# A change to a kernel

A Trainium2 kernel in raw Bass. Each change is traced through the code before it is run; then its result is given, and at the end why.

## The inputs

The reference program's inputs, by name, type and shape:

~~~text
x: float32 [32, 32, 256]
ctx_1024: float32 [32, 257, 256]
mask_BxSxS_ik0: int32 [32, 32, 32]
mask_BxS2_if0: int32 [32, 257]
L0_xattn_Wq1: float32 [256, 512]
L0_xattn_Wk1: float32 [256, 512]
L0_xattn_Wv1: float32 [256, 512]
L0_xattn_Wk2: float32 [256, 512]
L0_xattn_Wv2: float32 [256, 512]
L0_xattn_Wo: float32 [512, 256]
L0_xattn_bo: float32 [256]
L0_attn_Wq: float32 [256, 256]
L0_attn_bq: float32 [256]
L0_attn_Wk: float32 [256, 256]
L0_attn_bk: float32 [256]
L0_attn_Wv: float32 [256, 256]
L0_attn_bv: float32 [256]
L0_attn_Wg: float32 [256, 256]
L0_attn_bg: float32 [256]
L0_attn_gamma: float32 [16]
L0_ffn_gate_w: float32 [8, 256]
L0_ffn_gate_b: float32 [8]
L0_ffn_w1: float32 [8, 256, 1024]
L0_ffn_b1: float32 [8, 1024]
L0_ffn_w2: float32 [8, 1024, 256]
L0_ffn_b2: float32 [8, 256]
L0_ffn_sw1: float32 [256, 1024]
L0_ffn_sb1: float32 [1024]
L0_ffn_sw2: float32 [1024, 256]
L0_ffn_sb2: float32 [256]
L1_xattn_sa_w: float32 [6, 4, 256, 256]
L1_xattn_sa_b: float32 [6, 4, 256]
L1_xattn_ca_w: float32 [6, 4, 256, 256]
L1_xattn_ca_b: float32 [6, 4, 256]
L1_xattn_ln_g: float32 [6, 3, 256]
L1_xattn_ln_b: float32 [6, 3, 256]
L1_xattn_w1: float32 [6, 256, 1024]
L1_xattn_b1: float32 [6, 1024]
L1_xattn_w2: float32 [6, 1024, 256]
L1_xattn_b2: float32 [6, 256]
L1_attn_Wqkv: float32 [256, 768]
L1_attn_Wo: float32 [256, 256]
L1_attn_bo: float32 [256]
L1_ffn_g1: float32 [256]
L1_ffn_be1: float32 [256]
L1_ffn_mix_w: float32 [256, 256]
L1_ffn_mix_b: float32 [256]
L1_ffn_g2: float32 [256]
L1_ffn_be2: float32 [256]
L1_ffn_router_w: float32 [256, 8]
L1_ffn_w1: float32 [8, 256, 1024]
L1_ffn_b1: float32 [8, 1024]
L1_ffn_w2: float32 [8, 1024, 256]
L1_ffn_b2: float32 [8, 256]
L2_xattn_Wk: float32 [256, 256]
L2_xattn_bk: float32 [256]
L2_xattn_Wv: float32 [256, 256]
L2_xattn_bv: float32 [256]
L2_xattn_Wq: float32 [256, 256]
L2_xattn_bq: float32 [256]
L2_xattn_Woff: float32 [80, 256]
L2_xattn_boff: float32 [80]
L2_xattn_Wo: float32 [256, 256]
L2_xattn_bo: float32 [256]
L2_attn_proj_mat: float32 [16, 128]
L2_attn_Wq: float32 [256, 256]
L2_attn_bq: float32 [256]
L2_attn_Wk: float32 [256, 256]
L2_attn_bk: float32 [256]
L2_attn_Wv: float32 [256, 256]
L2_attn_bv: float32 [256]
L2_attn_Wo: float32 [256, 256]
L2_attn_bo: float32 [256]
L2_ffn_w_gate: int32 [768, 256]
L2_ffn_w_up: int32 [768, 256]
L2_ffn_w_down: int32 [256, 768]
L3_xattn_Wq: float32 [256, 256]
L3_xattn_bq: float32 [256]
L3_xattn_Wkv: float32 [512, 256]
L3_xattn_bkv: float32 [512]
L3_xattn_q_gamma: float32 [16]
L3_xattn_q_beta: float32 [16]
L3_xattn_k_gamma: float32 [16]
L3_xattn_k_beta: float32 [16]
L3_xattn_Wproj: float32 [256, 256]
L3_xattn_bproj: float32 [256]
L3_attn_a_logit: float32 [256]
L3_attn_W_dx: float32 [272, 256]
L3_attn_b_dx: float32 [256]
L3_attn_W_x: float32 [272, 256]
L3_attn_b_x: float32 [256]
L3_attn_W_gx: float32 [256, 256]
L3_attn_b_gx: float32 [256]
L3_attn_W_ga: float32 [256, 256]
L3_attn_b_ga: float32 [256]
L3_attn_W_o: float32 [256, 256]
L3_attn_b_o: float32 [256]
L3_ffn_Wq: float32 [256, 256]
L3_ffn_bq: float32 [256]
L3_ffn_Wk: float32 [256, 256]
L3_ffn_bk: float32 [256]
L3_ffn_Wv: float32 [256, 256]
L3_ffn_bv: float32 [256]
L3_ffn_Wp: float32 [256, 256]
L3_ffn_bp: float32 [256]
L3_ffn_Wr: float32 [15, 256]
L3_ffn_br: float32 [15]
L3_ffn_Ws: float32 [2, 256]
L3_ffn_bs: float32 [2]
L3_ffn_temperature: float32 [16, 1, 1]
L3_ffn_query_embedding: float32 [16, 1, 16]
~~~

## The kernel

This version passes the check below. Parts that the changes do not touch are left out, as marked.

~~~python
from contextlib import ExitStack
import numpy as np
import concourse.bass as bass
from concourse import mybir
F32 = mybir.dt.float32
I32 = mybir.dt.int32
ALU = mybir.AluOpType
ACT = mybir.ActivationFunctionType
AX = mybir.AxisListType
P = 128
NB = 32
LQ = 32
LK = 257
D = 256
DC = D // P
GB = P // LQ
NG = NB // GB
CT = GB * LK
VT = -(-CT // P)
# ... lines 20 to 22 left out
NL = 6
# ... lines 24 to 81 left out
    at, out = 0, {}
# ... lines 83 to 105 left out
def signals(st, nc, tag, names):
    made = {n: st.enter_context(nc.semaphore(f"{tag}_{n}")) for n in names.split()}
    return made, list(made.values())
def end_round(nc, handles):
    nums = sorted(h.num for h in handles)
    at = 0
# ... lines 112 to 116 left out
        at = end + 1
# ... lines 118 to 120 left out
    def link(ins, behind=0):
        count[0] += 1
        ins.then_inc(sem, 1)
        if count[0] > behind:
            eng.wait_ge(sem, count[0] - behind)
# ... lines 126 to 133 left out
def power(E, pool, s, n, out, x, add, exponent="minus_half"):
    pool.wait_ge(s["var_ready"], n + 1)
    E.nc.gpsimd.tensor_scalar(out, x, add, None, ALU.add).then_inc(s["added_eps"], 1)
# ... lines 137 to 140 left out
    E.nc.gpsimd.tensor_tensor(out, out, e, ALU.pow).then_inc(s["power_ready"], 1)
# ... lines 142 to 145 left out
    E.nc.all_engine_barrier(sem_only=True)
def send_for(E, name, pairs):
    if name not in E.loads:
        E.loads[name] = (E.st.enter_context(E.nc.semaphore(f"{name}_weights")), len(pairs))
# ... lines 150 to 153 left out
def fill(E, tag, pairs):
    nc = E.nc
    with ExitStack() as st:
        s, handles = signals(st, nc, tag + "_fill", "filled")
        with nc.Block(no_gpsimd_drain=True) as block:
            @block.vector
            def _(dve):
                for ap, value in pairs:
                    nc.vector.memset(ap, value).then_inc(s["filled"], 1)
                dve.wait_ge(s["filled"], len(pairs))
        end_round(nc, handles)
def joint_attention(E, tag, wq, wk, wv, wo, own_w, rows):
    nc, ps = E.nc, E.ps
# ... lines 167 to 171 left out
    SCORE, TURN, HEAD, JOB = 0, 2, 4, 5
    JB = 8 - JOB
    first = [("n", 0, "act"), ("q", 0, "dve"), ("k1", 0, "act")]
    for K in range(2):
        first += [("K", (K, m), "act") for m in range(M)] + [("V", (K, c), "dve") for c in range(2)] + [("rest", K, "dve")]
    order = {-1: [first]}
    for it in range(T + 2):
# ... lines 179 to 198 left out
        s, handles = signals(st, nc, tag, "n_ready job_done evac_dve evac_act scores_done max_ready exp_done transposed copied_dve copied_act "
                             "pv_done heads_ready turned attn_copied x_done ctx0 ctx1 zeroed dve_step var_ready added_eps power_ready")
        def sb(name, shape):
            return st.enter_context(nc.sbuf_tensor(f"{tag}_{name}", shape, F32))
        n_sb, stats, nT, ytmp = sb("n", [P, D]), sb("stats", [P, 9]), sb("nT", [P, DC, P]), sb("ytmp", [P, D])
        qT, KT = sb("qT", [P, 2, M, P]), sb("KT", [P, 2, GB, M, KS])
        V, rest = sb("V", [P, 3, 2, 8 * dh]), sb("rest", [P, 3, 8 * dh])
        probs, pT = sb("probs", [P, 2, 2, dh + KS]), sb("pT", [P, 2, 2, 3, P])
        negmax, sums, heads, attnT = sb("negmax", [P, 2, 2]), sb("sums", [P, 2, 2]), sb("heads", [P, 2, 2, dh]), sb("attnT", [P, 2, M, P])
# ... lines 208 to 364 left out
                    v.tensor_reduce(negmax[:, K % 2], ps[:, SCORE:SCORE + 2, 0:KS], AX.X, ALU.max, negate=True).then_inc(s["max_ready"], 1)
                def copy_transposed(K):
                    dve.wait_ge(s["transposed"], K + 1)
                    if K >= 2:
                        dve.wait_ge(s["pv_done"], K - 1)
                    v.tensor_copy(pT[:, K % 2, 1].rearrange("p c t -> p (c t)"), ps[:, TURN + 1, 0:3 * P]).then_inc(s["copied_dve"], 1)
# ... lines 371 to 436 left out
                def copy_transposed(K):
                    act.wait_ge(s["transposed"], K + 1)
                    if K >= 2:
                        act.wait_ge(s["pv_done"], K - 1)
                    nc.scalar.copy(pT[:, K % 2, 0].rearrange("p c t -> p (c t)"), ps[:, TURN, 0:3 * P]).then_inc(s["copied_act"], 1)
# ... lines 442 to 462 left out
    nc, ps = E.nc, E.ps
    U = DC * GB
    ROUND = 2
    KC = 3
    PV, JOB = 4, 5
# ... lines 468 to 482 left out
        s, handles = signals(st, nc, tag, "n_ready job_done evac_dve evac_act scores_done max_ready exp_done "
                             "transposed copied_dve copied_act pv_done pv_used heads_ready y_ready x_done spread_ready shares_done "
                             "ctx1 ctx0 dve_step act_step norm_sq logs rstd_ready keys_ready var_ready added_eps power_ready zeroed")
        def sb(name, shape):
            return st.enter_context(nc.sbuf_tensor(f"{tag}_{name}", shape, F32))
        n_sb, stats, nT, qT = sb("n", [P, D]), sb("stats", [P, 9]), sb("nT", [P, DC, P]), sb("qT", [P, DC, P])
        qblk = sb("qblk", [P, 2, DC, GB, 2 * LQ])
        KT, V = sb("KT", [P, 2, DC, CT]), sb("V", [P, 2, VT, D])
        probs, pT = sb("probs", [P, GB, 2, KC * P]), sb("pT", [P, 2, KC, 2 * P])
        negmax = sb("negmax", [P, 2, 2])
        blend, attnT, ytmp = sb("blend", [P, GB, LQ]), sb("attnT", [P, DC, P]), sb("ytmp", [P, D])
        totals, spread = sb("totals", [P, 2, 2, GB]), sb("spread", [P, 2, GB, LQ])
# ... lines 495 to 676 left out
                        v.tensor_reduce(negmax[:, K % 2], ps[:, 0:2, 0:LK], AX.X, ALU.max, negate=True).then_inc(s["max_ready"], 1)
# ... lines 678 to 682 left out
                            last = v.tensor_tensor(spread[:, t], E.c("pick").unsqueeze(1).to_broadcast([P, GB, LQ]), r[:, t].unsqueeze(2).to_broadcast([P, GB, LQ]), ALU.mult)
                        last.then_inc(s["spread_ready"], 1)
                    def copy_transposed(K):
                        dve.wait_ge(s["transposed"], K + 1)
                        if K >= 2:
                            dve.wait_ge(s["pv_done"], K - 1)
                        v.tensor_copy(pT[:, K % 2, :, P:2 * P], ps[:, 3, 0:KC * P].rearrange("p (c t) -> p c t", c=KC)).then_inc(s["copied_dve"], 1)
# ... lines 690 to 697 left out
                        link(v.tensor_scalar(blend[:], both[:, :, 0], E.c("pairmask")[:, 0:1], None, ALU.mult))
                        link(v.scalar_tensor_tensor(blend[:], both[:, :, 1], E.c("pairmask")[:, 1:2], blend[:], ALU.mult, ALU.add))
                        v.tensor_tensor(at, ps[:, PV, D:D + P].rearrange("p (j q) -> p j q", j=GB), blend[:], ALU.mult).then_inc(s["heads_ready"], 1)
# ... lines 701 to 795 left out
def self_attention(E, tag, w, rows, bq=None, bk=None, rope=None, unit_norm=False, query_scale=None,
                   decay=None, gate_bias=None, heads_gate=None, source=None, finish="residual"):
    nc, ps = E.nc, E.ps
# ... lines 799 to 802 left out
        s, handles = signals(st, nc, tag, "n_ready nT_psum nT_ready qk_psum qk_sb v_psum v_ready gate_ready rot_psum squared norm_psum "
                             "qblk_ready scores_done rows_ready shifted exp_done pT_ready pv_done pv_used heads_ready "
                             "attn_ready y_ready dve_step logs rstd_ready var_ready added_eps power_ready")
        def sb(name, shape):
            return st.enter_context(nc.sbuf_tensor(f"{tag}_{name}", [P, ROUND] + shape, F32))
        n_sb, stats, nT = sb("n", [D]), sb("stats", [9]), sb("nT", [DC, P])
        attnT = nT
        qk, v_sb, probs = sb("qk", [4, P]), sb("v", [GB, D]), sb("probs", [16, LQ])
        ytmp = v_sb[:, :, 0]
        tmp, big = sb("tmp", [4, P]), sb("sums", [16])
        pT = tmp.rearrange("p g a b -> p g (a b)")
# ... lines 814 to 816 left out
        own = st.enter_context(nc.sbuf_tensor(f"{tag}_own", [P, DC * GB, 2, LQ], F32))
# ... lines 818 to 954 left out
                        v.tensor_tensor(pr, S, big[:, gi].unsqueeze(2).to_broadcast([P, 16, LQ]), ALU.subtract).then_inc(s["shifted"], 1)
# ... lines 956 to 969 left out
                        v.tensor_reduce(attnT[:, gi].rearrange("p c (j q) -> p (c j) q", q=LQ), own[:].rearrange("p a h q -> p a q h"), AX.X, ALU.add).then_inc(s["heads_ready"], 1)
# ... lines 971 to 989 left out
                            v.tensor_copy(lg[:, 32:49], lg[:, 0:17]).then_inc(s["shifted"], 1)
# ... lines 991 to 1057 left out
def feature_major(E, tag, nT, pre=None, gating=None, extra_bias=None, route=None):
    nc, ps = E.nc, E.ps
    with ExitStack() as st:
        s, handles = signals(st, nc, tag, "n_ready nT_psum nT_ready n1T_psum n1T_ready mix_done logits_done act_in act_out comb_ready combT_psum "
                             "combT_ready b2_done chosen ranked placed dve_step var_ready added_eps power_ready")
# ... lines 1063 to 1067 left out
        if gating:
            gw, gb, kind, comb, b2 = gating
            sc, eq, one1, one2, both, t8, where = (st.enter_context(nc.sbuf_tensor(f"{tag}_{n}", [P, NG, NE], F32)) for n in ("sc", "eq", "one1", "one2", "both", "t8", "where"))
# ... lines 1071 to 1243 left out
def mlp_block(E, s, bufs, nT, steps, chunks, func, glu=False, loads=(), norm=None):
    nc, ps = E.nc, E.ps
# ... lines 1246 to 1330 left out
                    link(v.tensor_tensor(h, h, row("b2"), ALU.add))
# ... lines 1332 to 1357 left out
MLP_SIGNALS = "up_done hid_ready sil_ready down_done added load_a load_b dve_step var_ready added_eps power_ready"
# ... lines 1359 to 1362 left out
    sb = lambda name, shape, dt=F32: st.enter_context(E.nc.sbuf_tensor(f"{tag}_{name}", [P] + shape, dt))
# ... lines 1364 to 1367 left out
def sparse_mixture(E, tag, w12, b1, r, func, nT, shared=None):
# ... lines 1369 to 1373 left out
    WB = len(halves)
    with ExitStack() as st:
        s, handles = signals(st, nc, tag, "rows_0 rows_1 w1_0 w1_1 w1_2 w2_0 w2_1 w2_2 xT_psum xT_ready up_done hid_ready down_done y_ready y_stored_0 y_stored_1 dve_step added")
        def sb(name, shape):
            return st.enter_context(nc.sbuf_tensor(f"{tag}_{name}", [P] + shape, F32))
# ... lines 1379 to 1381 left out
        with nc.Block(no_gpsimd_drain=True) as block:
# ... lines 1383 to 1411 left out
            def _(pe):
                mm, tr = nc.tensor.matmul, nc.tensor.transpose
# ... lines 1414 to 1459 left out
            def _(act):
                for n in range(N):
                    if n >= 2:
                        act.wait_ge(s["down_done"], n - 1)
                    for h in range(2):
                        act.wait_ge(s["up_done"], 2 * n + h + 1)
                        for i in range(4):
                            m = 4 * h + i
                            bias = E.cols[:, r.shared_b1 + m:r.shared_b1 + m + 1] if n < T else b1_sb[:, (n - T) % WB, m:m + 1]
# ... lines 1469 to 1506 left out
                        nc.gpsimd.indirect_dma_start(picked[:, k, g], None, E.sorted_out.rearrange("b p d -> (b p) d"), bass.IndirectOffsetOnAxis(ap=r.place[:, k, g:g + 1], axis=0)).then_inc(r.gathered[g], 16)
# ... lines 1508 to 1516 stand in the diff
        return ("V", i, "dve")
    UNIT_JOBS = [
        [("S0", None, "act"), k_job(0), v_job(0), k_job(1), v_job(1)],
        [("n", None, "act"), ("S1q", None, "dve"), k_job(2), ("S1k", None, "act"), k_job(3)],
        [("q", None, "act"), k_job(4), ("Y", None, "dve")],
# ... lines 1522 to 1531 stand in the diff
    ca_wq, ca_wk, ca_wv, ca_wo = four(E.wA)
    dm_w1, dm_w2 = E.wB[:, 0:2 * FF].rearrange("p (c n) -> p c n", c=DC), E.wB[:, 2 * FF:4 * FF].rearrange("p (c n) -> p c n", c=FC)
# ... lines 1534 to 1549 stand in the diff
        floor = sb("floor", [1])
# ... lines 1551 to 1557 stand in the diff
            return (dst, layer_of(name, layer).rearrange("l a (c p) n -> (l p) a c n", p=P)[:, i])
        def cols_from(name, layer, lo, hi, dst):
            return (dst, layer_of(name, layer).rearrange("l p n -> (l p) n")[:, lo:hi])
        def rows_from(name, layer, lo, hi, dst):
            return (dst, layer_of(name, layer)[:, lo:hi].rearrange("l r d -> l (r d)").partition_broadcast(P).rearrange("p l (r d) -> p (l r) d", d=D))
        def loads_of(layer):
            return {
                "w_sa_qk": [weight_from("sa_w", layer, 0, sa_wq), weight_from("sa_w", layer, 1, sa_wk), cols_from("sa_cols", layer, 0, 4, sa_cols[:])],
                "w_sa_v": [weight_from("sa_w", layer, 2, sa_wv)],
# ... lines 1567 to 1573 stand in the diff
                         cols_from("mlp_cols", layer, 0, 8, dm_cols[:]), rows_from("mlp_rows", layer, 0, 3, E.rB[:, 0:3])],
# ... lines 1575 to 1581 stand in the diff
            first_ca = next(i for i, p in enumerate(steps) if p["ca"] is not None)
            c1, c2 = (1, 2) if carry else (0, 0)
            jobs, at = [], {}
# ... lines 1585 to 1591 stand in the diff
                e = jobs[n][4]
                return "evac_" + e, sum(j[4] == e for j in jobs[:n + 1])
# ... lines 1594 to 1600 left out
            def need(eng, name, n):
                if n > 0:
                    eng.wait_ge(s[name], n)
            def need_evacuated(eng, step, kind, arg=None):
                eng.wait_ge(s[evac_count(at[step, kind, arg])[0]], evac_count(at[step, kind, arg])[1])
            def ca_unit(it):
                if it < 0:
                    return (it, 7, (it % U) // GB, it % GB) if carry and it >= -2 else None
                if it >= N * U or steps[it // U]["ca"] is None:
                    return None
                return it - first_ca * U, steps[it // U]["ca"], it % U // GB, it % GB
# ... lines 1612 to 1634 left out
            with nc.Block(no_gpsimd_drain=True) as blk:
                @blk.sync
                def _(sp):
                    def send(name):
                        for dst, src in loads[name]:
                            sp.dma_start(dst, src).then_inc(s[name], 16)
                    for step, parts in enumerate(steps):
# ... lines 1642 to 1648 stand in the diff
                            send("w_ca_o")
                            sp.wait_ge(s["h_dm"], 1)
                            send("w_dm")
                        if step == step5 and "w_sa_qk" in loads:
# ... lines 1653 to 1655 left out
                            sp.wait_ge(s["job_done"], at[step, "S2", None] + 1)
                            send("w_sa_v")
                            sp.wait_ge(s["h_sa"], order_of("sa", step))
                            send("w_sa_o")
                        if step == step6 and "w_ca_q" in loads:
                            need_evacuated(sp, step, "q")
# ... lines 1662 to 1668 stand in the diff
                    for par in range(2):
                        need(sp, f"ctx{par}", 16 * ctx_count(par, N))
                @blk.tensor
                def _(pe):
                    mm, tr = nc.tensor.matmul, nc.tensor.transpose
                    def job(n, step, u, kind, arg, engine):
                        o = ps[:, RING + n % RB]
                        tile = steps[step][PART[kind]]
                        if n >= RB:
                            pe.wait_ge(s[evac_count(n - RB)[0]], evac_count(n - RB)[1])
# ... lines 1679 to 1695 left out
                        elif kind == "K":
                            m, j = arg
                            if arg == (0, 0):
                                need(pe, f"ctx{tile % 2}", 16 * ctx_count(tile % 2, step))
                                need_weights(pe, "w_ca_k", step, step7)
# ... lines 1701 to 1711 stand in the diff
                            for c in range(DC):
                                last = mm(o[:, 0:D], attnT[:, c], ca_wo[:, c], start=c == 0, stop=c == DC - 1)
# ... lines 1714 to 1723 left out
                        elif kind == "S6":
                            need_evacuated(pe, step, "S2")
                            pe.wait_ge(s["pT_ready"], order_of("sa", step))
# ... lines 1727 to 1748 left out
                        last.then_inc(s["job_done"], 1)
                    def scores(it, k, tile, cc, j):
# ... lines 1751 to 1754 left out
                        for r in (0, 2, 1, 3):
                            rows, half = slice(32 * r, 32 * (r + 1)), slice(64 * (r % 2), 64 * (r % 2 + 1))
                            last = mm(ps[half, r // 2, 0:LK], qblk[rows, tile % 2, cc, j], KT[rows, tile % 2, cc, j * LK:(j + 1) * LK], start=True, stop=True)
# ... lines 1758 to 1784 stand in the diff
                            scores(it, *ca_unit(it))
                        if ca_unit(it - 1):
# ... lines 1787 to 1792 left out
                def _(dve):
# ... lines 1794 to 1796 left out
                    def norm_statistics(o, kind, n, tile):
                        y = ytmp[kind][:]
                        v.tensor_tensor(y, o[:, 0:D], LN_ROWS[kind][:, 0], ALU.add).then_inc(s["evac_dve"], 1)
                        dve.wait_ge(s["evac_dve"], evac_count(n)[1])
                        link(v.tensor_tensor(y, y, E.h[:, tile], ALU.add))
                        link(v.bn_stats(stats[kind][:, 0:6], y))
                        v.bn_aggr(stats[kind][:, 6:8], stats[kind][:, 0:6]).then_inc(s["var_ready"], 1)
                        norms[0] += 1
                        return norms[0]
                    def norm_apply(kind, count, tile):
                        y = ytmp[kind][:]
                        dve.wait_ge(s["power_ready"], count)
# ... lines 1809 to 1812 left out
                    def take(n, step, u, kind, arg, engine):
# ... lines 1814 to 1817 left out
                        dve.wait_ge(s["job_done"], n + 1)
                        if kind == "S1q":
                            for m in range(DC):
                                last = v.scalar_tensor_tensor(
# ... lines 1822 to 1829 stand in the diff
                            last = v.transpose(sa_sc[:].rearrange("p h k -> p (h k)"), o)
                        elif kind == "S6":
                            both = o.rearrange("p (c j h q) -> p c j h q", c=DC, j=GB, h=2)
# ... lines 1833 to 1841 left out
                        last.then_inc(s["evac_dve"], 1)
# ... lines 1843 to 1866 stand in the diff
                            last = v.tensor_tensor(
                                qblk[:, steps[step]["prep"] % 2, m].rearrange("p j (h q) -> p j h q", h=2), qT[:, m].rearrange("p (j q) -> p j q", j=GB).unsqueeze(2).to_broadcast([P, GB, 2, LQ]),
                                E.c("qmask32").unsqueeze(1).unsqueeze(3).to_broadcast([P, GB, 2, LQ]), ALU.mult)
                        last.then_inc(s["qblk_ready"], 1)
                    def self_shift(step):
# ... lines 1872 to 1875 left out
                        v.tensor_tensor(sa_sc[:], sa_sc[:], sa_max[:].unsqueeze(2).to_broadcast([P, 16, LQ]), ALU.subtract).then_inc(s["shifted"], 1)
                    def self_shares(step):
                        dve.wait_ge(s["soft_done"], order_of("sa", step))
# ... lines 1879 to 1881 left out
                        v.transpose(sa_pT[:], sa_sc[:].rearrange("p h k -> p (h k)")).then_inc(s["pT_ready"], 1)
                    for it in range(N * U):
# ... lines 1884 to 1891 stand in the diff
                            if (it - 1) % GB == GB - 1:
# ... lines 1893 to 1898 stand in the diff
                            self_shift(step)
# ... lines 1900 to 1913 left out
                def _(act):
                    a = nc.scalar.activation
                    def take(n, step, u, kind, arg, engine):
# ... lines 1917 to 1920 left out
                        act.wait_ge(s["job_done"], n + 1)
# ... lines 1922 to 1924 left out
                        elif kind == "K":
                            m, j = arg
                            last = a(KT[:, tile % 2, m, j * LK:(j + 1) * LK], o[:, 0:LK], ACT.Identity, bias=ca_bk[:, m:m + 1])
# ... lines 1928 to 1933 stand in the diff
                        else:
                            for i in range(4):
                                m = 4 * arg + i
                                last = a(hid[:, m], o[:, i * P:(i + 1) * P], ACT.Relu, bias=dm_cols[:, m:m + 1])
# ... lines 1938 to 1952 stand in the diff
                            exponentials(*ca_unit(it))
# ... lines 1954 to 1957 left out
                        if steps[step]["sa"] is not None and u == 3:
                            act.wait_ge(s["shifted"], order_of("sa", step))
                            a(sa_sc[:], sa_sc[:], ACT.Exp).then_inc(s["soft_done"], 1)
            end_round(nc, handles)
        def parts(ca=None, out=None, dm=None, prep=None, sa=None):
# ... lines 1963 to 1968 left out
def decoder(E, A):
    nc = E.nc
    with ExitStack() as st:
        s, handles = signals(st, nc, "dec", "ints dve_step var_ready added_eps power_ready")
        ints = st.enter_context(nc.sbuf_tensor("mask_ints", [P, NG, LQ], I32))
        masked = st.enter_context(nc.sbuf_tensor("mask_zero", [P, NG, LQ], I32))
        stats = st.enter_context(nc.sbuf_tensor("dec_stats", [P, NG, 9], F32))
        with nc.Block(no_gpsimd_drain=True) as block:
            @block.sync
            def _(sp):
                sp.dma_start(ints[:], A["mask_BxSxS_ik0"].rearrange("b q k -> (b q) k").rearrange("(g p) k -> p g k", p=P)).then_inc(s["ints"], 16)
# ... lines 1980 to 2000 left out
def prepare_decay(E, gamma_sb, decay):
    nc = E.nc
    with ExitStack() as st:
        s, handles = signals(st, nc, "decay", "sig act_step neg")
# ... lines 2005 to 2015 left out
def prepare_centred(E, raw, centred, bias_in, bias_out):
    nc, ps = E.nc, E.ps
    with ExitStack() as st:
        s, handles = signals(st, nc, "cent", "done copied")
# ... lines 2020 to 2039 left out
NS = NK * LQ
def sampled_attention(E, A, pack, bo):
    nc, ps = E.nc, E.ps
    T = NB
    PAIR, BACK, RING = 2, 4, 6
# ... lines 2045 to 2052 left out
    first = [("n", 0, "act"), ("q", 0, "dve"), ("off", 0, "dve"), ("own", None, "dve")] + [("KV", (K, c), "act") for K in range(2) for c in range(2)]
# ... lines 2054 to 2075 left out
    with ExitStack() as st:
        s, handles = signals(st, nc, "l2x", "mask_loaded n_ready job_done evac_dve evac_act abs_done hats skv_done skv_copied prod_done exp_done p_ready "
                             "edge_distance pb_done mult_done attn_ready x_done summed diag edges ctx_ready ix_ready stored ctx_back scored "
                             "b0 b1 b2 ctx0 ctx1 ctx2 ctx3 last at0 at1 dve_step pool_step var_ready added_eps power_ready")
        def sb(name, shape, dt=F32):
            return st.enter_context(nc.sbuf_tensor(f"l2x_{name}", shape, dt))
# ... lines 2082 to 2089 left out
        KV = sb("KV", [P, NKV, 2, 512])
# ... lines 2091 to 2483 left out
def fourier_attention(E, w, rows, bq, bk, proj):
# ... lines 2485 to 2491 left out
    with ExitStack() as st:
        s, handles = signals(st, nc, "four", "n_ready nT_psum nT_ready qk_psum qk_ready v_psum v_ready p_done turns_ready rounded frac_ready sin_ready abs_ready cos_ready "
                             "scores_done masked o_done o_ready oT_psum oT_ready y_ready x_done dve_step var_ready added_eps power_ready")
        def sb(name, shape):
            return st.enter_context(nc.sbuf_tensor(f"four_{name}", [P] + shape, F32))
# ... lines 2497 to 2662 left out
def gated_mlp(E, w_ints, up, down):
    nc = E.nc
    HC = HID // P
    with ExitStack() as st:
        s, handles = signals(st, nc, "glu", MLP_SIGNALS)
        t, pre = signals(st, nc, "deq", "scaled")
        nT = st.enter_context(nc.sbuf_tensor("glu_nT", [P, DC, NG * P], F32))
# ... lines 2670 to 2682 left out
def gated_recurrence(E, w, rows):
# ... lines 2684 to 2687 left out
    with ExitStack() as st:
        def sb(name, shape):
            return st.enter_context(nc.sbuf_tensor(f"rec_{name}", [P] + shape, F32))
        nT = sb("nT", [DC, NG * P])
        feature_major(E, "rect", nT)
        s, handles = signals(st, nc, "rec", "expit rest_ready root_ready xh_psum xh_ready gates_psum gates_ready scan_done y_ready x_done dve_step var_ready added_eps power_ready")
# ... lines 2694 to 2696 left out
        with nc.Block(no_gpsimd_drain=True) as block:
# ... lines 2698 to 2748 left out
            def _(dve):
# ... lines 2750 to 2753 left out
                v.tensor_scalar(keep[:], keep[:], -1.0, 1.0, ALU.mult, ALU.add).then_inc(s["var_ready"], 1)
                dve.wait_ge(s["power_ready"], 1)
# ... lines 2756 to 2783 left out
def prepare_softplus(E, out):
    nc = E.nc
    with ExitStack() as st:
        s, handles = signals(st, nc, "sp", "abs exp ln dve_step")
        a = st.enter_context(nc.sbuf_tensor("sp_a", [P, DC], F32))
        with nc.Block(no_gpsimd_drain=True) as block:
# ... lines 2790 to 2798 left out
            def _(act):
                act.wait_ge(s["abs"], 1)
                nc.scalar.activation(a[:], a[:], ACT.Exp, scale=-1.0).then_inc(s["exp"], 1)
                act.wait_ge(s["exp"], 1)
                nc.scalar.activation(a[:], a[:], ACT.Ln, bias=E.c("one")).then_inc(s["ln"], 1)
        end_round(nc, handles)
def build(nc, A, only=None):
    with ExitStack() as st:
        def sb(name, shape, dt=F32):
            return st.enter_context(nc.sbuf_tensor(name, shape, dt))
# ... lines 2809 to 2816 left out
        E.rA, E.rB, E.rC = (sb(f"rows_{k}", [P, ROW, D]) for k in "abc")
        const, cols, small, short = sb("const", [P, CONST_W]), sb("cols", [P, COL_W]), sb("small", [P, SMALL_W]), sb("short", [P, SHORT_W])
# ... lines 2819 to 2824 stand in the diff
        E.col = lambda n: cols[:, COL_AT[n][0]:sum(COL_AT[n])]
        E.small = lambda n: small[:, SMALL_AT[n][0]:sum(SMALL_AT[n])].rearrange("p (c n) -> p c n", c=DC)
# ... lines 2827 to 2850 left out
        E.positions = nc.dram_tensor("positions", (2, NG, GB, 16 * NK * LQ), F32).ap()
# ... lines 2852 to 2858 stand in the diff
        send_for(E, "L0x", L0x + [(L0x_wo, chunked(A["L0_xattn_Wo"]))] + rows(E.rA, 0, ["L0_xattn_bo"]))
        send_for(E, "L0a", L0a + rows(E.rC, 0, ["L0_attn_bv"]))
        await_weights(E, "first")
# ... lines 2862 to 2873 left out
        if run(2):
            with nc.sbuf_tensor("l0f_nT", [P, DC, NG * P], F32) as nT, ExitStack() as own:
# ... lines 2876 to 2887 left out
        if run(5):
            with nc.sbuf_tensor("l1f_nT", [P, DC, NG * P], F32) as nT, ExitStack() as own:
# ... lines 2890 to 2922 left out
        if run(11):
            with nc.sbuf_tensor("softplus", [P, DC], F32) as sp:
# ... lines 2925 to 2929 left out
def arrays_of(inputs):
    a = {k: np.asarray(v) for k, v in inputs.items()}
    f = lambda x: np.ascontiguousarray(x)
    def columns(v):
        return np.asarray(v).reshape(-1, P).T
# ... lines 2935 to 2946 left out
    out = {
# ... lines 2948 to 2961 left out
        "L0_b1": a["L0_ffn_b1"].reshape(NE, FC, P).transpose(0, 2, 1),
        "L1_b1": a["L1_ffn_b1"].reshape(NE, FC, P).transpose(0, 2, 1),
# ... lines 2964 to 2970 stand in the diff
        "mlp_rows": np.stack([a["L1_xattn_b2"], g[:, 2], b[:, 2]], 1),
# ... lines 2972 to 2987 left out
def kernel(**inputs):
# ... lines 2989 to 2992 left out
    A = {k: nc.dram_tensor(f"in_{k}", v.shape, mybir.dt.from_np(v.dtype), kind="ExternalInput").ap() for k, v in arrays.items()}
    A["out"] = nc.dram_tensor("out", (NB * LQ, D), F32, kind="ExternalOutput").ap()
# ... lines 2995 to 2997 left out
~~~

## The check

Each version is built for the chip and then run in the instruction-level simulator with its race detector on. The run must end, and the outputs must be finite and agree with the reference within bounds. A version can fail by a data race, a semaphore race, a deadlock, NaN or inf, wrong values, a read of memory that it has not written, or a refusal by the build. The simulator fills memory that was never written with NaN and refuses most reads of bytes that still belong to an earlier tile.

## Change 1, to the kernel above

~~~diff
--- before.py
+++ after.py
@@ -1508,9 +1508,10 @@
         end_round(nc, handles + [r.scattered] + r.gathered)
 def decoder_layers(E, A, masked):
     nc, ps = E.nc, E.ps
-    KC = 3
+    KC = 2
+    VC = GB * KC
     U = DC * GB
-    PV, RING, RB = 4, 5, 3
+    TURN, PV, RING, RB = 2, 3, 4, 4
     def k_job(i):
         return ("K", (i // GB, i % GB), "act")
     def v_job(i):
@@ -1522,10 +1523,10 @@
         [("S3", None, "dve"), k_job(5), v_job(2), k_job(6)],
         [("D0", None, "act"), v_job(3), v_job(4), v_job(5)],
         [("S2", None, "dve"), ("D1", 0, "act"), k_job(7), v_job(6)],
-        [("S6", None, "dve"), ("D2", 1, "act"), v_job(7), v_job(8)],
+        [("S6", None, "dve"), ("D2", 1, "act"), v_job(7), ("X", None, "act")],
         [("S7", None, "dve"), ("D3", None, "dve")],
     ]
-    PART = {"n": "prep", "q": "prep", "K": "prep", "V": "prep", "Y": "out", "S0": "sa", "S1q": "sa", "S1k": "sa", "S2": "sa", "S3": "sa", "S6": "sa", "S7": "sa",
+    PART = {"n": "prep", "X": "prep", "q": "prep", "K": "prep", "V": "prep", "Y": "out", "S0": "sa", "S1q": "sa", "S1k": "sa", "S2": "sa", "S3": "sa", "S6": "sa", "S7": "sa",
             "D0": "dm", "D1": "dm", "D2": "dm", "D3": "dm"}
     four = lambda w: [w[:, i * 512:(i + 1) * 512].rearrange("p (c n) -> p c n", c=DC) for i in range(4)]
     sa_wq, sa_wk, sa_wv, sa_wo = four(E.wC)
@@ -1534,16 +1535,17 @@
     sa_qblk = E.wA[:, 2048:4096].rearrange("p (c h n) -> p c h n", c=DC, h=8)
     LN_ROWS = {"ca": E.rA[:, 1:4], "sa": E.rC[:, 0:3], "dm": E.rB[:, 0:3]}
     with ExitStack() as st:
-        s, handles = signals(st, nc, "layers", "job_done evac_dve evac_act scores_done max_ready exp_done transposed copied_dve copied_act pv_done heads_ready "
-                             "spread_ready shares_done shifted soft_done pT_ready qblk_ready h_sa h_ca h_dm var_ready added_eps power_ready dve_step "
+        s, handles = signals(st, nc, "layers", "job_done evac_dve evac_act scores_done max_ready exp_done transposed copied pv_done heads_ready "
+                             "spread_ready shares_done shifted last_moved soft_done pT_ready qblk_ready h_sa h_ca h_dm var_ready added_eps power_ready dve_step "
                              "ctx0 ctx1 w_sa_qk w_sa_v w_sa_o w_ca_q w_ca_k w_ca_v w_ca_o w_dm")
         def sb(name, shape):
             return st.enter_context(nc.sbuf_tensor(f"layers_{name}", [P] + shape, F32))
         nT, qT, qblk = sb("nT", [DC, P]), sb("qT", [DC, P]), sb("qblk", [2, DC, GB, 2 * LQ])
-        KT, V = sb("KT", [2, DC, CT]), sb("V", [2, VT, D])
-        probs, pT = sb("probs", [GB, 2, KC * P]), sb("pT", [2, KC, 2 * P])
-        negmax, totals, spread = sb("negmax", [2, 2]), sb("totals", [2, 2, GB]), sb("spread", [2, GB, LQ])
-        blend, attnT = sb("blend", [GB, LQ]), sb("attnT", [DC, P])
+        KT, V = sb("KT", [2, DC, CT]), sb("V", [2, VC, D])
+        probs, pT = sb("probs", [DC, GB, 2, LK]), sb("pT", [2, 2, KC, P])
+        negmax, totals, spread = sb("negmax", [2, 2]), sb("totals", [2, 2, GB]), sb("spread", [2, 2, GB, LQ])
+        blend, attnT = sb("blend", [2, GB, LQ]), sb("attnT", [DC, P])
+        rates, last_v = sb("rates", [2, 2, GB]), sb("last_v", [2, DC, NB])
         sa_nT, sa_k, sa_v = sb("sa_nT", [DC, P]), sb("sa_k", [DC, P]), sb("sa_v", [GB, D])
         sa_sc, sa_pT, sa_attnT = sb("sa_sc", [16, LQ]), sb("sa_pT", [16 * LQ]), sb("sa_attnT", [DC, P])
         sa_blend, sa_max, sa_sum = sb("sa_blend", [DC, GB, LQ]), sb("sa_max", [16]), sb("sa_sum", [16])
@@ -1551,7 +1553,7 @@
         dm_nT, hid = sb("dm_nT", [DC, P]), sb("hid", [FC, P])
         ytmp = {k: sb(f"y_{k}", [D]) for k in ("ca", "sa", "dm")}
         stats = {k: sb(f"stats_{k}", [9]) for k in ("ca", "sa", "dm")}
-        sa_cols, sa_bv, ca_bq, ca_bk, dm_cols = sb("sa_cols", [4]), sb("sa_bv", [2]), sb("ca_bq", [2]), sb("ca_bk", [2]), sb("dm_cols", [8])
+        sa_cols, sa_bv, ca_bq, ca_bk, ca_bv, dm_cols = sb("sa_cols", [4]), sb("sa_bv", [2]), sb("ca_bq", [2]), sb("ca_bk", [2]), sb("ca_bv", [2]), sb("dm_cols", [8])
         def layer_of(name, layer):
             return A[name][bass.ds(layer, 1)]
         def weight_from(name, layer, i, dst):
@@ -1567,7 +1569,7 @@
                 "w_sa_o": [weight_from("sa_w", layer, 3, sa_wo), cols_from("sa_cols", layer, 4, 6, sa_bv[:]), rows_from("sa_rows", layer, 1, 4, E.rC[:, 0:3])],
                 "w_ca_q": [weight_from("ca_w", layer, 0, ca_wq), cols_from("ca_cols", layer, 0, 2, ca_bq[:])],
                 "w_ca_k": [weight_from("ca_w", layer, 1, ca_wk), cols_from("ca_cols", layer, 2, 4, ca_bk[:])],
-                "w_ca_v": [weight_from("ca_w", layer, 2, ca_wv), rows_from("ca_rows", layer, 0, 1, E.rA[:, 0:1])],
+                "w_ca_v": [weight_from("ca_w", layer, 2, ca_wv), cols_from("ca_cols", layer, 4, 6, ca_bv[:]), rows_from("ca_rows", layer, 0, 1, E.rA[:, 0:1])],
                 "w_ca_o": [weight_from("ca_w", layer, 3, ca_wo), rows_from("ca_rows", layer, 1, 4, E.rA[:, 1:4])],
                 "w_dm": [(dm_w1, layer_of("L1_xattn_w1", layer).rearrange("a (c p) n -> (a p) c n", p=P)),
                          (dm_w2, layer_of("L1_xattn_w2", layer).rearrange("a (c p) n -> (a p) c n", p=P)),
@@ -1575,7 +1577,7 @@
             }
         first_loads = loads_of(0)
         send_for(E, "layer0", [pair for group in first_loads.values() for pair in group])
-        fill(E, "layers", [(probs[:], 0.0), (floor[:], -10000.0), (V[:, 0, VT - 1], 0.0), (V[:, 1, VT - 1], 0.0)])
+        fill(E, "layers", [(floor[:], -10000.0)])
         await_weights(E, "layer0")
         def layer_block(layer, steps, carry, last):
             N = len(steps)
@@ -1585,7 +1587,7 @@
             for step, parts in enumerate(steps):
                 for u in range(U):
                     for kind, arg, engine in UNIT_JOBS[u]:
-                        if parts[PART[kind]] is not None:
+                        if parts[PART[kind]] is not None and (kind != "X" or parts["prep"] == 0):
                             at[step, kind, arg] = len(jobs)
                             jobs.append((step, u, kind, arg, engine))
             def evac_count(n):
@@ -1642,7 +1644,7 @@
                         if step in ctx_loads:
                             tile = ctx_loads[step]
                             if step and steps[step - 1]["prep"] is not None:
-                                sp.wait_ge(s["job_done"], at[step - 1, "V", VT - 1] + 1)
+                                sp.wait_ge(s["job_done"], at[step - 1, "V", VC - 1] + 1)
                             sp.dma_start(E.ctx[:, tile % 2], A["ctx"][tile]).then_inc(s[f"ctx{tile % 2}"], 16)
                         if step == 0 and carry:
                             sp.wait_ge(s["h_ca"], 1)
@@ -1662,7 +1664,7 @@
                             send("w_ca_q")
                             need_evacuated(sp, step, "K", (DC - 1, GB - 1))
                             send("w_ca_k")
-                            need_evacuated(sp, step, "V", VT - 1)
+                            need_evacuated(sp, step, "V", VC - 1)
                             send("w_ca_v")
                     for name in loads:
                         sp.wait_ge(s[name], 16 * len(loads[name]))
@@ -1701,11 +1703,15 @@
                             for c in range(DC):
                                 last = mm(o[:, 0:LK], ca_wk[:, c, m * P:(m + 1) * P], E.ctx[:, tile % 2, c, j * LK:(j + 1) * LK], start=c == 0, stop=c == DC - 1)
                         elif kind == "V":
-                            w = min(P, CT - arg * P)
+                            first = arg // KC * LK + 1 + arg % KC * P
                             if arg == 0:
                                 need_weights(pe, "w_ca_v", step, step7)
                             for c in range(DC):
-                                last = mm(o[0:w, 0:D], E.ctx[:, tile % 2, c, arg * P:arg * P + w], ca_wv[:, c], start=c == 0, stop=c == DC - 1)
+                                last = mm(o[:, 0:D], E.ctx[:, tile % 2, c, first:first + P], ca_wv[:, c], start=c == 0, stop=c == DC - 1)
+                        elif kind == "X":
+                            for m in range(DC):
+                                for c in range(DC):
+                                    last = mm(o[:, m * NB:(m + 1) * NB], ca_wv[:, c, m * P:(m + 1) * P], E.last[:, c], start=c == 0, stop=c == DC - 1)
                         elif kind == "Y":
                             need(pe, "heads_ready", DC * g_of(step) + c1)
                             need_weights(pe, "w_ca_o", step, 1)
@@ -1758,27 +1764,25 @@
                         last.then_inc(s["scores_done"], 1)
                     def transposes(k, tile, cc, j):
                         need(pe, "exp_done", 2 * (k + 1))
-                        need(pe, "copied_dve", k + c1)
-                        need(pe, "copied_act", k + c1)
+                        need(pe, "copied", k + c1)
                         for t in range(2):
                             for c in range(KC):
-                                last = tr(ps[:, 2 + t, c * P:(c + 1) * P], probs[:, j, t, c * P:(c + 1) * P], E.c("ident"))
+                                last = tr(ps[:, TURN, (KC * t + c) * P:(KC * t + c + 1) * P], probs[:, cc, j, t, 1 + c * P:1 + (c + 1) * P], E.c("ident"))
                         last.then_inc(s["transposed"], 1)
                     def values(k, tile, cc, j):
-                        need(pe, "copied_dve", k + 1 + c1)
-                        need(pe, "copied_act", k + 1 + c1)
+                        need(pe, "copied", k + 1 + c1)
                         if j == 0:
                             need(pe, "heads_ready", k // GB + c1)
-                            if cc == 0 and k >= 0 and (k // U + first_ca - 1, "V", VT - 1) in at:
-                                need_evacuated(pe, k // U + first_ca - 1, "V", VT - 1)
+                            if cc == 0 and k >= 0 and (k // U + first_ca - 1, "V", VC - 1) in at:
+                                need_evacuated(pe, k // U + first_ca - 1, "V", VC - 1)
                         for c in range(KC):
                             for i in range(4):
-                                last = mm(ps[32 * i:32 * (i + 1), PV, j * 64:(j + 1) * 64], V[:, tile % 2, 2 * j + c, cc * P + 32 * i:cc * P + 32 * (i + 1)], pT[:, k % 2, c, 64 * i:64 * (i + 1)], start=c == 0, stop=c == KC - 1)
+                                last = mm(ps[32 * i:32 * (i + 1), PV, j * 64:(j + 1) * 64], V[:, tile % 2, KC * j + c, cc * P + 32 * i:cc * P + 32 * (i + 1)], pT[:, k % 2, i // 2, c, 64 * (i % 2):64 * (i % 2 + 1)], start=c == 0, stop=c == KC - 1)
                         last.then_inc(s["pv_done"], 1)
                         if j == GB - 1:
                             pe.wait_ge(s["spread_ready"], k // GB + 1 + c1)
                             for t in range(2):
-                                last = mm(ps[64 * t:64 * (t + 1), PV, D:D + P], E.c("headcol"), spread[:, t].rearrange("p j q -> p (j q)"), start=True, stop=True)
+                                last = mm(ps[64 * t:64 * (t + 1), PV, D:2 * D], E.c("headcol"), spread[:, t].rearrange("p s j q -> p (s j q)"), start=True, stop=True)
                             last.then_inc(s["shares_done"], 1)
                     for it in range(N * U):
                         if ca_unit(it):
@@ -1822,8 +1826,7 @@
                                     sa_qblk[:, m], o[:, m * P:(m + 1) * P].unsqueeze(1).to_broadcast([P, 8, P]),
                                     sa_cols[:, m:m + 1], E.c("qmask8").unsqueeze(2).to_broadcast([P, 8, P]), ALU.add, ALU.mult)
                         elif kind == "V":
-                            w = min(P, CT - arg * P)
-                            last = v.tensor_tensor(V[0:w, tile % 2, arg], o[0:w, 0:D], E.rA[0:w, 0], ALU.add)
+                            last = v.tensor_tensor(V[:, tile % 2, arg], o[:, 0:D], E.rA[:, 0], ALU.add)
                         elif kind == "S2":
                             last = v.tensor_tensor(sa_v[:], o[:, 0:D].unsqueeze(1).to_broadcast([P, GB, D]), E.c("rowmask").unsqueeze(2).to_broadcast([P, GB, D]), ALU.mult)
                         elif kind == "S3":
@@ -1843,24 +1846,22 @@
                     def maxima(k, tile, cc, j):
                         dve.wait_ge(s["scores_done"], k + 1)
                         v.tensor_reduce(negmax[:, k % 2], ps[:, 0:2, 0:LK], AX.X, ALU.max, negate=True).then_inc(s["max_ready"], 1)
-                    def copy_transposed(k, tile, cc, j):
-                        dve.wait_ge(s["transposed"], k + 1 + c1)
-                        need(dve, "pv_done", k - 1 + c2)
-                        v.tensor_copy(pT[:, k % 2, :, P:2 * P], ps[:, 3, 0:KC * P].rearrange("p (c t) -> p c t", c=KC)).then_inc(s["copied_dve"], 1)
                     def reciprocals(k, tile, cc, j):
                         need(dve, "exp_done", 2 * (k + 1))
-                        r = totals[:, cc]
-                        link(v.reciprocal(r, r))
-                        for t in range(2):
-                            last = v.tensor_tensor(spread[:, t], E.c("pick").unsqueeze(1).to_broadcast([P, GB, LQ]), r[:, t].unsqueeze(2).to_broadcast([P, GB, LQ]), ALU.mult)
-                        last.then_inc(s["spread_ready"], 1)
+                        link(v.reciprocal(rates[:, :, 0], totals[:, cc]))
+                        link(v.tensor_tensor(rates[:, :, 1], rates[:, :, 0], probs[:, cc, :, :, 0].rearrange("p j t -> p t j"), ALU.mult))
+                        v.tensor_tensor(spread[:].rearrange("p t s j q -> p (t s j) q"), E.c("pick").unsqueeze(1).to_broadcast([P, 4 * GB, LQ]),
+                                        rates[:].rearrange("p t s j -> p (t s j)").unsqueeze(2).to_broadcast([P, 4 * GB, LQ]), ALU.mult).then_inc(s["spread_ready"], 1)
                     def own_heads(k, tile, cc, j):
                         dve.wait_ge(s["pv_done"], k + 1 + c2)
                         dve.wait_ge(s["shares_done"], k // GB + 1 + c1)
                         both = ps[:, PV, 0:2 * P].rearrange("p (j h q) -> p j h q", j=GB, h=2)
-                        link(v.tensor_scalar(blend[:], both[:, :, 0], E.c("pairmask")[:, 0:1], None, ALU.mult))
-                        link(v.scalar_tensor_tensor(blend[:], both[:, :, 1], E.c("pairmask")[:, 1:2], blend[:], ALU.mult, ALU.add))
-                        v.tensor_tensor(attnT[:, cc].rearrange("p (j q) -> p j q", j=GB), ps[:, PV, D:D + P].rearrange("p (j q) -> p j q", j=GB), blend[:], ALU.mult).then_inc(s["heads_ready"], 1)
+                        own, last_share = blend[:, 0], blend[:, 1]
+                        link(v.tensor_scalar(own, both[:, :, 0], E.c("pairmask")[:, 0:1], None, ALU.mult))
+                        v.tensor_tensor(last_share, ps[:, PV, D + P:2 * D].rearrange("p (j q) -> p j q", j=GB), last_v[:, 0, cc, GB * tile:GB * (tile + 1)].unsqueeze(2).to_broadcast([P, GB, LQ]), ALU.mult)
+                        link(v.scalar_tensor_tensor(own, both[:, :, 1], E.c("pairmask")[:, 1:2], own, ALU.mult, ALU.add))
+                        link(v.tensor_tensor(own, ps[:, PV, D:D + P].rearrange("p (j q) -> p j q", j=GB), own, ALU.mult))
+                        v.tensor_tensor(attnT[:, cc].rearrange("p (j q) -> p j q", j=GB), own, last_share, ALU.add).then_inc(s["heads_ready"], 1)
                     def own_queries(step):
                         need_evacuated(dve, step, "q")
                         for m in range(DC):
@@ -1884,8 +1885,6 @@
                         step, u = it // U, it % U
                         if ca_unit(it):
                             maxima(*ca_unit(it))
-                        if ca_unit(it - 1):
-                            copy_transposed(*ca_unit(it - 1))
                         for a in jobs_in(it):
                             take(*a)
                         if ca_unit(it - 1):
@@ -1893,6 +1892,11 @@
                                 reciprocals(*ca_unit(it - 1))
                         if ca_unit(it - 2) and (it - 2) % GB == GB - 1:
                             own_heads(*ca_unit(it - 2))
+                        if it == first_ca * U + 2:
+                            if not carry:
+                                need_evacuated(dve, first_ca - 1, "X")
+                            v.tensor_copy(last_v[:, 0], last_v[:, 1]).then_inc(s["last_moved"], 1)
+                            dve.wait_ge(s["last_moved"], 1)
                         if steps[step]["prep"] is not None and u == 2:
                             own_queries(step)
                         if steps[step]["sa"] is not None and u == 3:
@@ -1928,6 +1932,11 @@
                         elif kind == "q":
                             for m in range(DC):
                                 last = a(qT[:, m], o[:, m * P:(m + 1) * P], ACT.Identity, bias=ca_bq[:, m:m + 1])
+                        elif kind == "X":
+                            if carry:
+                                act.wait_ge(s["last_moved"], 1)
+                            for m in range(DC):
+                                last = a(last_v[:, 1, m], o[:, m * NB:(m + 1) * NB], ACT.Identity, bias=ca_bv[:, m:m + 1])
                         elif kind == "S1k":
                             for m in range(DC):
                                 last = a(sa_k[:, m], o[:, m * P:(m + 1) * P], ACT.Identity, bias=sa_cols[:, 2 + m:3 + m])
@@ -1938,15 +1947,15 @@
                         last.then_inc(s["evac_act"], 1)
                     def exponentials(k, tile, cc, j):
                         act.wait_ge(s["max_ready"], k + 1)
-                        need(act, "transposed", k - GB + 1 + c1)
+                        need(act, "transposed", k - U + 1 + c1)
                         if j == 0:
                             need(act, "spread_ready", k // GB - 1 + c1)
                         for t in range(2):
-                            a(probs[:, j, t, j:j + LK], ps[:, t, 0:LK], ACT.Exp, bias=negmax[:, k % 2, t:t + 1], accum_out=totals[:, cc, t, j:j + 1]).then_inc(s["exp_done"], 1)
+                            a(probs[:, cc, j, t], ps[:, t, 0:LK], ACT.Exp, bias=negmax[:, k % 2, t:t + 1], accum_out=totals[:, cc, t, j:j + 1]).then_inc(s["exp_done"], 1)
                     def copy_transposed(k, tile, cc, j):
                         act.wait_ge(s["transposed"], k + 1 + c1)
                         need(act, "pv_done", k - 1 + c2)
-                        nc.scalar.copy(pT[:, k % 2, :, 0:P], ps[:, 2, 0:KC * P].rearrange("p (c t) -> p c t", c=KC)).then_inc(s["copied_act"], 1)
+                        nc.scalar.copy(pT[:, k % 2].rearrange("p t c x -> p (t c x)"), ps[:, TURN]).then_inc(s["copied"], 1)
                     for it in range(N * U):
                         step, u = it // U, it % U
                         if ca_unit(it):
@@ -2819,6 +2828,7 @@
         b2 = sb("expert_b2", [NE, 2, D])
         gamma_sb, decay = sb("gamma", [P, 16]), sb("decay", [P, 16, LQ])
         comb = sb("comb", [P, NG, NE])
+        E.last = sb("last_keys", [P, DC, NB])
         proj = sb("proj", [P, 8, P])
         E.cols = cols
         E.c = lambda n: const[:, CONST_AT[n][0]:sum(CONST_AT[n])]
@@ -2852,7 +2862,7 @@
         fill(E, "proj", [(proj[:], 0.0), (E.h[:], 0.0)])
         send_for(E, "rows_zero", [(E.sorted_rows[b], E.h[:, 0]) for b in range(NBLK)])
         first = [(const[:], A["const"]), (E.x[:], A["x"].rearrange("(g p) d -> p g d", p=P)), (cols[:], A["cols"]), (small[:], A["small"]),
-                 (short[:], A["short"].partition_broadcast(P)), (E.ctx[:, 0], A["ctx"][0]), (b2[:], A["expert_b2"])]
+                 (short[:], A["short"].partition_broadcast(P)), (E.ctx[:, 0], A["ctx"][0]), (E.last[:], A["ctx_last"]), (b2[:], A["expert_b2"])]
         first += [(gamma_sb[:], A["gamma"].partition_broadcast(P))]
         first += [(proj[16 * h:16 * h + 16, h], A["L2_attn_proj_mat"]) for h in range(8)]
         send_for(E, "first", first)
@@ -2964,7 +2974,7 @@
         "sa_w": again(a["L1_xattn_sa_w"]),
         "ca_w": a["L1_xattn_ca_w"],
         "sa_cols": np.stack([columns(a["L1_xattn_sa_b"][i, 0:3]) for i in range(NL)]),
-        "ca_cols": np.stack([columns(a["L1_xattn_ca_b"][i, 0:2]) for i in range(NL)]),
+        "ca_cols": np.stack([columns(a["L1_xattn_ca_b"][i, 0:3]) for i in range(NL)]),
         "mlp_cols": np.stack([columns(a["L1_xattn_b1"][i]) for i in range(NL)]),
         "sa_rows": again(np.stack([a["L1_xattn_sa_b"][:, 2], a["L1_xattn_sa_b"][:, 3], g[:, 0], b[:, 0]], 1)),
         "ca_rows": np.stack([a["L1_xattn_ca_b"][:, 2], a["L1_xattn_ca_b"][:, 3], g[:, 1], b[:, 1]], 1),
~~~

### Trace

1. The hunks in order.
   - Constants: KC 3→2, new VC=8, TURN=2, PV 4→3, ring from banks 5..7 to 4..7.
   - Jobs: V job 8 replaced by "X" on ACT; PART gains X.
   - Signals: `copied_dve`/`copied_act` become `copied`; `last_moved` added.
   - Buffers: V, probs, pT, spread, blend reshaped; rates, last_v, ca_bv new.
   - Loads: ca_bv joins `w_ca_v`; fill keeps only floor.
   - SP: waits use VC-1.
   - PE: V, X, transposes, values and shares.
   - DVE: its transposed copy removed; reciprocals and own_heads rewritten; last_v move added.
   - ACT: X, exponentials and a whole-bank copy.
   - build and arrays_of: E.last, `ctx_last`, third column group in ca_cols.

2. PSUM banks. Scores use 0 and 1, TURN 2, PV 3, ring `RING + n % RB` = 4..7. These are disjoint and end at 7. TURN receives columns (2t+c)*128, i.e. 0, 128, 256, 384, each 128 wide: exactly 512 fp32, so `ps[:, TURN]` is fully written. pT per slot is 2*2*128=512 elements, so the copy shapes match.

3. Can transposes overwrite TURN during the copy? PE waits `need(pe, "copied", k + c1)`. At k=0 without carry this is 0; at k=1 it is 1, the copy of k=0. With carry, k=-1 needs 0 and k=0 needs 1. ACT's copy waits `transposed` k+1+c1. Bank 2 always has one owner.

4. pT slot reuse: copy k needs `pv_done` k-1+c2, the count after unit k-2. In a carry block k=0 needs 1, the values of k=-2, which read slot 0. The removed DVE copy carried waits on `transposed` and `pv_done`; ACT's copy still has both, and DVE's own_heads still waits `pv_done` itself.

5. Layouts. V job arg covers keys `arg // 2 * 257 + 1 + arg % 2 * 128`: arg 0 keys 1..128, arg 1 129..256, arg 7 starts at 900 and ends at 1027, inside CT=1028. Probabilities transposed are columns 1..128 and 129..256. values uses `V[..., KC * j + c, ...]` with the same keys, and group i reads `pT[:, k % 2, i // 2, c, 64 * (i % 2)...]`, the old half split. The remaining column is key 0 of each item.

6. Is `E.last` key 0? `A["ctx_last"]` and the ctx layout are built in lines left out. Column 0 is excluded consistently in V and probs; choosing offset 1 fits a layout that places the odd key first, but this cannot be confirmed from printed lines. No printed line contradicts it.

7. Zero fills removed. Are stale NaNs reachable? exponentials writes all 257 columns of `probs[:, cc, j, t]`; every V row of all 128 partitions is evacuated. No padding is read, so nothing depends on the old zeros.

8. probs reuse across units. exponentials waits `transposed` k-U+1+c1. With carry, k=7 needs 1, the transposes of k=-1, which share cc=1, j=3. Without carry k=8 needs 1. The new DVE read `probs[:, cc, :, :, 0]` belongs to group g; the next writer is group g+2, whose j==0 wait is `spread_ready` g+1+c1, exactly after group g's spread. totals are covered alike.

9. reciprocals: rates[...,0] is linked, rates[...,1] is linked, then one multiply over 16 rows of 32. `p j t -> p t j` gives [128,2,4], matching. spread is read by PE for group g-1; DVE's earlier own_heads waited `shares_done` for g-1 before group g's reciprocals, at it 4g+1 against 4g+4. Safe.

10. Shares write `PV, D:2 * D`, columns 256..511, from 256 moving columns. Each is a single start/stop matmul after values finish. The Trainium skill says the PSUM page's first_mm clears bits over the bank but not data, so the finished values in 0..255 stay. Next group's values wait `heads_ready`.

11. own_heads: `last_share` has no increment. Does the final add race with it? It is followed on DVE by two linked operations whose completion is awaited; the Trainium skill's PSUM page says the VectorE queue is strict FIFO, so the later linked results cover it. Each multiply has one PSUM input. PV reads precede the final increment through links.

12. X job: m groups are sequential, 32 columns each, output [feature, batch]. ACT adds `ca_bv` per feature. last_v[:, 0, cc, 4*tile:4*tile+4] selects the right items: tile 7 reads 28..31. ca_cols now has 6 columns, and 4:6 is the value bias, the same ca_b index 2 used in ca_rows.

13. Who guards weights for X? It follows V arg 0 on PE in the same prep step, which calls `need_weights(pe, "w_ca_v", ...)`; the left-out helper's count is not printed, though other groups already have two or three pairs and the final SP wait uses len. ACT then waits on X's job_done. The next overwrite of ca_bv comes after step6's K evacuations on ACT, later than X on that engine.

14. last_v timing. Carry: at it=1 own_heads(-1, tile 7) still reads slot 0 of the old layer. The carry X waits for `last_moved`, so the layer's first_ca must precede its prep-0 step; step7's weight wait fits prep 0 of the next layer there. At it=first_ca*8+2 DVE copies slot 1 to 0 and waits; the first new reader is own_heads at +5. Without carry the move awaits `need_evacuated(dve, first_ca - 1, "X")`, emitted at u=6 of the preceding step.

15. In a non-carry block a later X has no `last_moved` wait. Could it overwrite slot 1 during the move? DVE waits on `last_moved` before later maxima, and ACT's later exponentials wait `max_ready` before reaching that X. Ordered. The move is far earlier than X, so the carry wait cannot cycle either.

16. DVE's V overwrite waits on `job_done`; the PE loop order of jobs and values that this relies on is in lines left out. Job args 0 and 1 at u=0 both belong to j=0, needing no later reader finished than old tiles 0 and 1 did.

17. Space: V -512, probs +1040, pT -512, spread +256, blend +128, rates 16, last_v 128, ca_bv 2, E.last 64: +610 fp32 = 2440 bytes. The total cannot be formed.

18. No printed line yields a fault. The riskiest new access is DVE's late read of probs column 0, closed by `need(act, "spread_ready", k // GB - 1 + c1)`. Residual doubt is the content of `ctx_last` and space. The forecast is a pass.

Verdict before the run: it passes the check (chance of passing: 77 in 100).

### Result

The version passed the check.

## Why change 1 passed

A near version failed with a data race:

~~~text
PsumBankConflict: PSUM bank conflict (core 0): Activation READ(banks) and the earlier DVE READ(banks) both use PSUM bank 2, partitions 0-31, and nothing orders them: the earlier instruction is DVE instruction #630 and engine Activation is only synchronized with DVE instructions through #629.
Prior Instruction I-11059 : DVE TensorCopy wait:S[layers_transposed]>=1 out=[dt.float32@layers_pT_set+128:[[1024, 128], [256, 2], [1, 128]]] in=[dt.float32@banks_set+1280:[[4096, 128], [1, 256]]]  update:S[layers_copied_dve]++1
[cut]
~~~

From that version to this one (the hunks that bear on the fault; 4 others are left out):

~~~diff
--- before.py
+++ after.py
@@ -1765,6 +1765,5 @@
                     def transposes(k, tile, cc, j):
                         need(pe, "exp_done", 2 * (k + 1))
-                        need(pe, "copied_dve", k + c1)
-                        need(pe, "copied_act", k + c1)
+                        need(pe, "copied", k + c1)
                         for t in range(2):
                             for c in range(KC):
@@ -1849,8 +1847,4 @@
                         dve.wait_ge(s["scores_done"], k + 1)
                         v.tensor_reduce(negmax[:, k % 2], ps[:, 0:2, 0:LK], AX.X, ALU.max, negate=True).then_inc(s["max_ready"], 1)
-                    def copy_transposed(k, tile, cc, j):
-                        dve.wait_ge(s["transposed"], k + 1 + c1)
-                        need(dve, "pv_done", k - 1 + c2)
-                        v.tensor_copy(pT[:, k % 2, :, P:2 * P], ps[:, TURN, KC * P:2 * KC * P].rearrange("p (c t) -> p c t", c=KC)).then_inc(s["copied_dve"], 1)
                     def reciprocals(k, tile, cc, j):
                         need(dve, "exp_done", 2 * (k + 1))
@@ -1892,6 +1886,4 @@
                         if ca_unit(it):
                             maxima(*ca_unit(it))
-                        if ca_unit(it - 1):
-                            copy_transposed(*ca_unit(it - 1))
                         for a in jobs_in(it):
                             take(*a)
@@ -1964,5 +1956,5 @@
                         act.wait_ge(s["transposed"], k + 1 + c1)
                         need(act, "pv_done", k - 1 + c2)
-                        nc.scalar.copy(pT[:, k % 2, :, 0:P], ps[:, TURN, 0:KC * P].rearrange("p (c t) -> p c t", c=KC)).then_inc(s["copied_act"], 1)
+                        nc.scalar.copy(pT[:, k % 2].rearrange("p t c x -> p (t c x)"), ps[:, TURN]).then_inc(s["copied"], 1)
                     for it in range(N * U):
                         step, u = it // U, it % U
~~~

The place where the near version broke is bank 2. With `KC = 2`, four transposed blocks of 128 columns fill `TURN` exactly. The old kernel put its halves in `ps[:, 2]`, copied by ACT, and `ps[:, 3]`, copied by DVE, so the two copies could run together.

The near version kept two copiers on the packed bank. DVE read `ps[:, TURN, KC * P:2 * KC * P]` and ACT read `ps[:, TURN, 0:KC * P]`; both waited only on `transposed` and `pv_done`. The message's `banks_set+1280` is 2*512+256, so the DVE half starts at column 256 of bank 2. Activation was synchronized only through DVE #629, while the DVE copy is #630. Its pair is two reads, of bank 2, unordered; that the ACT partner is the transposed copy is likely, since that line is cut.

The version that passes has one reader: `nc.scalar.copy(pT[:, k % 2].rearrange("p t c x -> p (t c x)"), ps[:, TURN]).then_inc(s["copied"], 1)`. PE refills after `need(pe, "copied", k + c1)`.

The deciding rule is in the message and on the Trainium skill's PSUM page: two engines on one bank and quadrant collide, reads against reads and disjoint columns included. Chip behaviour was not run.

The trace in hindsight. The forecast was right. Step 3 decided it: PE writes bank 2, one ACT copy reads it, and `transposed` and `copied` order them; step 4 noted the waits that left with the DVE copy. Step 18 ranks the probs column 0 read as riskiest, while the near run shows bank 2; step 3 had closed that. The sums recount: 512 columns, keys 900 to 1027, +610 fp32 or 2440 bytes. 

Steps 6, 13, 14 and 16 rested on left-out lines, and step 14's order of `first_ca` and the prep-0 step was a guess. The pass settles `ctx_last` content and space, and these guards for the simulator only.

To carry over. When a change packs data from two PSUM banks into one, check that no two engines still read that bank unordered, even at disjoint columns; two reads count.
